# A change to a kernel

A Trainium2 kernel in raw Bass. Each change is traced through the code before it is run; then its result is given, and at the end why.

## The inputs

From the reference program:

~~~python
kernel_name = 'mk_gnn_ffn_d4_gnn_r32_24a8f5'
~~~

The reference program's inputs, by name, type and shape:

~~~text
x: float32 [3125, 256]
src: int32 [50000]
dst: int32 [50000]
edge_attr_64: float32 [50000, 64]
L0_gnn_W_fc: float32 [256, 256]
L0_gnn_W_e: float32 [64, 256]
L0_gnn_attn_h: float32 [8, 32]
L0_gnn_attn_e: float32 [8, 32]
L0_gnn_attn_t: float32 [8, 32]
L0_gnn_bias: float32 [8, 32]
L0_ffn_Wr: float32 [256, 8]
L0_ffn_br: float32 [8]
L0_ffn_W1: float32 [8, 256, 256]
L0_ffn_b1: float32 [8, 256]
L0_ffn_g1: float32 [8, 256]
L0_ffn_be1: float32 [8, 256]
L0_ffn_m1: float32 [8, 256]
L0_ffn_v1: float32 [8, 256]
L0_ffn_W2: float32 [8, 256, 256]
L0_ffn_b2: float32 [8, 256]
L0_ffn_g2: float32 [8, 256]
L0_ffn_be2: float32 [8, 256]
L0_ffn_m2: float32 [8, 256]
L0_ffn_v2: float32 [8, 256]
L0_ffn_Wo: float32 [8, 256, 256]
L0_ffn_bo: float32 [8, 256]
L1_gnn_Wq: float32 [256, 256]
L1_gnn_bq: float32 [256]
L1_gnn_Wk: float32 [256, 256]
L1_gnn_bk: float32 [256]
L1_gnn_Wv: float32 [256, 256]
L1_gnn_bv: float32 [256]
L1_gnn_Ws: float32 [256, 256]
L1_gnn_bs: float32 [256]
L1_gnn_Wl: float32 [3, 256, 256]
L1_gnn_bl: float32 [3, 256]
L1_gnn_Wr: float32 [3, 256, 256]
L1_gnn_gamma: float32 [3, 256]
L1_gnn_beta: float32 [3, 256]
L1_gnn_alpha_res: float32 []
L1_ffn_Wg: float32 [256, 8]
L1_ffn_bg: float32 [8]
L1_ffn_bias: float32 [8]
L1_ffn_W1: float32 [8, 256, 512]
L1_ffn_b1: float32 [8, 512]
L1_ffn_W2: float32 [8, 512, 256]
L1_ffn_b2: float32 [8, 256]
L2_gnn_W: float32 [256, 256]
L2_gnn_att_src: float32 [4, 64]
L2_gnn_att_dst: float32 [4, 64]
L2_gnn_bias: float32 [256]
L2_ffn_router_w: float32 [8, 256]
L2_ffn_w1: float32 [8, 256, 256]
L2_ffn_b1: float32 [8, 256]
L2_ffn_w2: float32 [8, 256, 256]
L2_ffn_b2: float32 [8, 256]
L3_gnn_W_in: float32 [256, 256]
L3_gnn_b_in: float32 [256]
L3_gnn_W_u0: float32 [320, 256]
L3_gnn_b_u0: float32 [256]
L3_gnn_W_u1: float32 [320, 256]
L3_gnn_b_u1: float32 [256]
L3_gnn_W_ro: float32 [256, 256]
L3_gnn_b_ro: float32 [256]
L3_ffn_W_fx: float32 [256, 512]
L3_ffn_b_fx: float32 [512]
L3_ffn_W_x: float32 [256, 512]
L3_ffn_b_x: float32 [512]
L3_ffn_W_slice: float32 [64, 64]
L3_ffn_b_slice: float32 [64]
L3_ffn_W_q: float32 [64, 64]
L3_ffn_W_k: float32 [64, 64]
L3_ffn_W_v: float32 [64, 64]
L3_ffn_W_out: float32 [512, 256]
L3_ffn_b_out: float32 [256]
L3_ffn_temperature: float32 [1, 8, 1, 1]
~~~

## The kernel

This version passes the check below. Parts that the changes do not touch are left out, as marked.

~~~python
from contextlib import ExitStack
import numpy as np
import concourse.bass as bass
from concourse import mybir
ALU = mybir.AluOpType
ACT = mybir.ActivationFunctionType
F32 = mybir.dt.float32
BF16 = mybir.dt.bfloat16
I32 = mybir.dt.int32
U32 = mybir.dt.uint32
AX_X = mybir.AxisListType.X
ds = bass.ds
P = 128
N = 3125
NT = -(-N // P)
NP_ = NT * P
E = 50000
D = 256
KD = D // P
EA = 64
STEPS = 416
GROUPS = 4
SPG = STEPS // GROUPS
SLOTS = STEPS * P
ROWS = -(-E // P) + 1
# ... lines 26 to 28 left out
NE = 8
CH = 5
TOK = CH * P
assert STEPS >= ROWS - 1 + NT - 1 and NT % CH == 0
# ... lines 33 to 40 stand in the diff
        self.eng, self.sem, self.at = eng, sem, start
    def then(self, ins):
        ins.then_inc(self.sem, 1)
        self.at = self.at + 1
        return ins
    def wait(self):
        self.eng.wait_ge(self.sem, self.at)
    def link(self, ins):
        self.then(ins)
        self.wait()
# ... lines 51 to 55 left out
    def sem(self, name):
        s = self.nc.alloc_semaphore(name + "_" + str(self.nc.next_id()))
        self.sems.append(s)
        return s
    def sb(self, name, shape, dt):
        return self.ctx.enter_context(self.nc.sbuf_tensor(name + "_" + str(self.nc.next_id()), shape, dt))
    def ps(self, name, shape, dt=F32):
        return self.ctx.enter_context(self.nc.psum_tensor(name + "_" + str(self.nc.next_id()), shape, dt))
# ... lines 64 to 70 left out
def edge_steps(nc, g):
    with Phase(nc) as ph:
        sb, ps, sem = ph.sb, ph.ps, ph.sem
# ... lines 74 to 77 left out
        ones = sb("ones", [P, P], F32)
# ... lines 79 to 82 left out
        rows = sb("rows", [P, 2, NT], F32)
        span = sb("span", [P, NT], F32)
        nst = sb("nst", [P, NT], F32)
        cum = sb("cum", [P, NT], F32)
        first = sb("first", [P, NT], F32)
        base = sb("base", [P, NT + 1], F32)
# ... lines 89 to 97 left out
        zero_rows = sb("zero_rows", [P, D], F32)
        cnt_ps = ps("cnt_ps", [P, NT + 1])
        loaded, consts, counted, summed, done, own, stored, gown = (
            sem(x) for x in ("loaded", "consts", "counted", "summed", "done", "own", "stored", "gown"))
        with nc.Block() as block:
            @block.sync
            def _(sp):
                sp.dma_start(dst_i[:], g.ins["dst_grid"]).then_inc(loaded, 16)
                sp.wait_ge(done, 1)
                with nc.allow_non_contiguous_dma("step tables of 4-byte elements"):
                    sp.dma_start(g.row_dram.rearrange("(g p) -> p g", g=GROUPS), g.row_b[:]).then_inc(stored, 16)
                    sp.dma_start(g.tile_dram.rearrange("(g p) -> p g", g=GROUPS), tile_i[:]).then_inc(stored, 16)
                sp.wait_ge(stored, 32)
                sp.dma_start(g.row_row[:], g.row_dram.rearrange("(a n) -> a n", a=1)).then_inc(stored, 16)
# ... lines 112 to 118 stand in the diff
                o.then(nc.gpsimd.memset(ones[:], 1.0))
                o.then(nc.gpsimd.memset(g.ident[:], 0.0))
                o.then(nc.gpsimd.memset(g.identb[:], 0.0))
# ... lines 122 to 131 left out
            def _(dve):
                o = Order(dve, own)
                v = nc.vector
                dve.wait_ge(loaded, 16)
# ... lines 136 to 166 left out
            def _(pe):
                pe.wait_ge(counted, 1)
                nc.tensor.matmul(cnt_ps[:], ones[0:ER, :], cnt[:], start=True, stop=True).then_inc(summed, 1)
def slot_tables(nc, g):
    with Phase(nc) as ph:
        sb, ps, sem = ph.sb, ph.ps, ph.sem
# ... lines 173 to 184 left out
        turned = ps("turned", [P, 2, 512])
        loaded, own, tabbed, turn, taken, sent, sames, fr, loc_out = (sem(x) for x in (
            "loaded", "own", "tabbed", "turn", "taken", "sent", "sames", "fr", "loc_out"))
# ... lines 188 to 190 left out
            def _(pool):
                for q in range(GROUPS):
                    nc.gpsimd.indirect_dma_start(
                        out=ids_i[:, q, :, :].rearrange("p c l -> p (c l)"), out_offset=None, in_=g.ins["ids"],
                        in_offset=bass.IndirectOffsetOnAxis(ap=g.row_b[:, q:q + 1], axis=0)).then_inc(loaded, 16)
# ... lines 196 to 261 left out
def by_partition(ap):
    return ap.rearrange("(k p) c -> p k c", p=P)
# ... lines 264 to 270 left out
def node_rows(nc, g, srcs, w_drams, cols, bias, sinks, ln=False, xn=None, xt=None, relu_add=None):
    S = len(srcs)
# ... lines 273 to 277 left out
        sb, ps, sem = ph.sb, ph.ps, ph.sem
        w = sb("w", [P, S, KD, max(cols, 8)], F32)
        brow = sb("brow", [P, max(cols, 8)], F32)
        rows = sb("rows", [P, 2 * CH, D], F32) if ln and xn is None else None
# ... lines 282 to 287 left out
        ps_t = ps("ps_t", [P, 4, 512])
        ps_o = ps("ps_o", [P, 4, 512])
        w_in, own, rows_set, var_set, std_set, turned, taken, multiplied, summed, evacuated, stored = (sem(x) for x in (
            "w_in", "own", "rows_set", "var_set", "std_set", "turned", "taken", "multiplied", "summed", "evacuated", "stored"))
        loads = 16 * (len(w_drams) + (1 if bias is not None else 0))
# ... lines 293 to 423 left out
def loaded(nc, engine, row, at, n, top):
    _, values = nc.values_load_multi_w_load_instructions(
        row[0:1, ds(at, n)], engines=(engine,), min_val=0, max_val=top,
        skip_runtime_bounds_check_because="the step tables are clamped to this range where they are made")
    return values
class Ring:
    def __init__(self, nc, ph, g, name, width):
        self.nc, self.g = nc, g
        self.rows = ph.sb(f"{name}_rows", [P, W, width], F32)
        self.got = [ph.sem(f"{name}_got{b}") for b in range(Q)]
    def program(self, pool, table, used, at, kept=None):
        for n in range(STEPS // Q):
            if n >= Q:
                pool.wait_ge(used, at(n - Q))
                if kept is not None:
                    pool.wait_ge(kept[n % Q], 16 * (n // Q))
            for j in range(Q):
                self.nc.gpsimd.indirect_dma_start(
                    out=self.rows[:, (n % Q) * Q + j, :], out_offset=None, in_=table,
                    in_offset=bass.IndirectOffsetOnAxis(ap=self.g.src_a[:, n * Q + j:n * Q + j + 1], axis=0)
                ).then_inc(self.got[n % Q], 16)
def edge_sum(nc, g, table, acc, extra, heads=0):
    X = extra.shape[2] if extra is not None else 0
    C = D + X
    with Phase(nc) as ph:
        sb, ps, sem = ph.sb, ph.ps, ph.sem
# ... lines 450 to 465 stand in the diff
                    b = n % Q
                    if n >= Q:
                        sp.wait_ge(msg_set, n - Q + 1)
                    sp.dma_start(ring.rows[:, b * Q:(b + 1) * Q, :].rearrange("p j d -> p (j d)"), g.slot_rows[n]
                                 ).then_inc(ring.got[b], 16)
            @block.vector
            def _(dve):
                v = nc.vector
                v.memset(acc[:, :, 0:C], 0.0).then_inc(zeroed, 1)
                v.memset(odd[:], 0.0).then_inc(zeroed, 1)
                dve.wait_ge(zeroed, 2)
                dve.sem_inc(added, 8)
                def prepare(i, b):
# ... lines 479 to 491 stand in the diff
                        n = b * Q + j
                        dve.wait_ge(summed, i * W + n + 9)
                        dve.wait_ge(added, i * W + n + 7)
                        to = (odd if j % 2 else acc)[:, ds(tiles[j], 1), 0:C].rearrange("p a c -> p (a c)")
# ... lines 496 to 507 stand in the diff
                dve.wait_ge(added, STEPS + 8)
# ... lines 509 to 520 stand in the diff
                with nc.tensor.Fori(0, LOOPS) as i:
                    for b in range(Q):
                        pe.wait_ge(sel_set, i * Q + b + 1)
                        if X:
                            pe.wait_ge(extra_set, i * Q + b + 1)
                            pe.wait_ge(msg_set, i * Q + b + 1)
                        else:
                            pe.wait_ge(ring.got[b], i * share + share)
                        for j in range(Q):
                            n = b * Q + j
                            rhs = msg[:, b % 2, j, :] if X else ring.rows[:, n, :]
                            pe.wait_ge(added, i * W + n + 1)
                            nc.tensor.matmul(ps_a[:, n % 8, 0:C], sel[:, b % 2, j, :], rhs, start=True, stop=True).then_inc(summed, 1)
def edge_logits(nc, g, table, width, node_cols, logits, value0, key0, second=None, attr_w=None, dot_scale=None):
    C = node_cols.shape[2]
    H = logits.shape[2]
    with Phase(nc) as ph:
        sb, ps, sem = ph.sb, ph.ps, ph.sem
        ring = Ring(nc, ph, g, "logit", width)
# ... lines 540 to 548 left out
        sel_set, made, read, own = (sem(x) for x in ("sel_set", "made", "read", "own"))
# ... lines 550 to 555 left out
            def _(pool):
                ring.program(pool, table, read, lambda n: n + 3, kept)
# ... lines 558 to 571 left out
            def _(act):
                for n in range(STEPS // Q):
                    b = n % Q
                    act.wait_ge(ring.got[b], (n // Q) * 64 + 64)
                    act.dma_start(g.slot_rows[n].rearrange("p (j d) -> p j d", d=D),
                                  ring.rows[:, b * Q:(b + 1) * Q, value0:value0 + D]).then_inc(kept[b], 16)
                for b in range(Q):
                    act.wait_ge(kept[b], LOOPS * 16)
# ... lines 580 to 608 left out
                def body(i, more):
                    for b in range(Q):
                        if b + 1 < Q:
                            select(i, b + 1)
                        elif more:
                            select(i + 1, 0)
                        combine(i, b)
# ... lines 616 to 636 left out
def segment_max(nc, g, logits, maxima, H):
    C = {8: 16, 4: 32, 1: 104}[H]
    CH_, L = C * H, STEPS // C
    S = L * P
    B4 = -(-L // 4)
    with Phase(nc) as ph:
        sb, ps, sem = ph.sb, ph.ps, ph.sem
# ... lines 644 to 648 left out
        through = sb("through", [CH_, 2], F32)
# ... lines 650 to 654 left out
        ps_c = ps("ps_c", [P, 512])
        ps_s = ps("ps_s", [P, 512])
        cut_in, own, laid, turned, kept, ended, lined, carried, begun, topped, back, taken = (sem(x) for x in (
            "cut_in", "own", "laid", "turned", "kept", "ended", "lined", "carried", "begun", "topped", "back", "taken"))
        with nc.Block() as block:
            @block.sync
            def _(sp):
                for c in range(C):
                    at = g.cut_slots[c * S:c * S + S + 1]
                    sp.dma_start(cut[c * H:(c + 1) * H, :], at.partition_broadcast(H)).then_inc(cut_in, 16)
                sp.wait_ge(cut_in, 16 * C)
# ... lines 666 to 734 left out
def bulk(nc, steps, loads=()):
    with Phase(nc) as ph:
        turn, loaded = ph.sem("turn"), ph.sem("loaded")
        with nc.Block() as block:
            @block.sync
            def _(sp):
                for out, in_ in loads:
                    sp.dma_start(out, in_).then_inc(loaded, 16)
                if loads:
                    sp.wait_ge(loaded, 16 * len(loads))
            @block.vector
            def _(dve):
                if loads:
                    dve.wait_ge(loaded, 16 * len(loads))
                for n, (who, make) in enumerate(steps):
                    if who == "v":
                        if n:
                            dve.wait_ge(turn, n)
                        make(nc.vector).then_inc(turn, 1)
            @block.scalar
            def _(act):
                if loads:
                    act.wait_ge(loaded, 16 * len(loads))
                for n, (who, make) in enumerate(steps):
                    if who == "a":
                        if n:
                            act.wait_ge(turn, n)
                        make(nc.scalar).then_inc(turn, 1)
def experts(nc, g, xt, hidden, w_last, b_last, wts):
    L = len(hidden)
# ... lines 765 to 773 left out
    at = {k: n for n, k in enumerate(inner)}
# ... lines 775 to 778 left out
        sb, ps, sem = ph.sb, ph.ps, ph.sem
        ws = [sb(f"w{l}", [P, NE, dims[l] // P, dims[l + 1]], F32) for l in range(L + 1)]
        hid = [sb(f"hid{l}", [P, 2, dims[l + 1] // P, TOK], F32) for l in range(L)]
        b_out = sb("b_out", [P, NE, D], F32)
        wc = sb("wc", [P, CH, NE], F32)
        part = sb("part", [P, CH, D], F32)
        shift = sb("shift", [P, CH, D], F32)
        y = sb("y", [P, CH, D], F32)
        ps_h = ps("ps_h", [P, 4, 512])
        ps_y = ps("ps_y", [P, 4, 512])
        w_in = [sem(f"w_in{e}") for e in range(NE)]
        b_in, made, shaped, made_y, added, stored, wc_in, own, shifted = (sem(x) for x in (
            "b_in", "made", "shaped", "made_y", "added", "stored", "wc_in", "own", "shifted"))
        with nc.Block() as block:
            @block.sync
            def _(sp):
                for e in range(NE):
                    for l in range(L + 1):
                        wd = hidden[l][0] if l < L else w_last
                        sp.dma_start(ws[l][:, e, :, :], by_partition(wd[e])).then_inc(w_in[e], 16)
                for e in range(NE):
                    sp.dma_start(b_out[:, e, :], b_last[e].partition_broadcast(P)).then_inc(b_in, 16)
                for e in range(NE):
                    sp.wait_ge(w_in[e], 16 * (L + 1))
# ... lines 803 to 894 left out
            def _(sp):
                for to, of in pairs:
                    sp.dma_start(to, of).then_inc(out, 16)
                sp.wait_ge(out, 16 * len(pairs))
# ... lines 899 to 902 left out
        sb = ph.sb
# ... lines 904 to 926 left out
        edge_sum(nc, g, None, acc, logits, heads=8)
        bias = sb("bias", [P, D], F32)
# ... lines 929 to 939 left out
    bc = lambda a: a.unsqueeze(2).broadcast_to([P, NT, NE])
# ... lines 941 to 946 left out
def ffn0(nc, g):
    with Phase(nc) as ph:
        sb = ph.sb
        xt = sb("xt", [P, KD, NP_], F32)
        w = sb("w", [P, NT, NE], F32)
        top, tot = sb("top", [P, NT], F32), sb("tot", [P, NT], F32)
        vec = [sb(f"vec{q}", [P, 5, NE, KD], F32) for q in range(2)]
        node_rows(nc, g, [g.x], [(g.ins["L0_ffn_Wr"], 0, 0)], NE, g.ins["L0_ffn_br"], [(0, NE, w, None)], ln=True, xt=xt)
        steps = softmax8(w[:], top[:], tot[:])
# ... lines 956 to 962 left out
                      ("v", lambda v, b=b, ga=ga: v.tensor_mul(b, b, ga)),
                      ("v", lambda v, b=b, be=be: v.tensor_add(b, b, be))]
        bulk(nc, steps, loads=[(vec[q][:], (g.ins["L0_ffn_vec1"], g.ins["L0_ffn_vec2"])[q]) for q in range(2)])
# ... lines 966 to 978 stand in the diff
        steps = [("v", lambda v: v.tensor_copy(iota[:], g.lane[:, 0:NE]))]
        for r in rows:
            steps.append(("v", lambda v, r=r: v.tensor_tensor(w[:], w[:], across(r[:]), ALU.add)))
        def largest(of, top, hot):
            return [("v", lambda v: v.tensor_reduce(top[:], of, AX_X, ALU.max)),
                    ("v", lambda v: v.tensor_tensor(eq[:], of, bc(top[:]), ALU.is_lt)),
                    ("v", lambda v: v.tensor_scalar(eq[:], eq[:], 100.0, None, ALU.mult)),
                    ("v", lambda v: v.tensor_tensor(eq[:], eq[:], across(iota[:]), ALU.add)),
                    ("v", lambda v: v.tensor_reduce(idx[:], eq[:], AX_X, ALU.min)),
                    ("v", lambda v: v.tensor_tensor(hot[:], across(iota[:]), bc(idx[:]), ALU.is_equal))]
# ... lines 989 to 1004 stand in the diff
        h = sb("h", [P, NT, D], F32)
        acc = sb("acc", [P, NT, AC], F32)
        extra = sb("extra", [P, STEPS, 2], F32)
        with Phase(nc) as p2:
# ... lines 1009 to 1011 left out
            with Phase(nc) as p3:
                k = p3.sb("k", [P, NT, D], F32)
                v_ = acc[:, :, 0:D]
                node_rows(nc, g, [g.x], [(g.ins["L1_gnn_Wq"], 0, 0), (g.ins["L1_gnn_Wk"], 0, D), (g.ins["L1_gnn_Wv"], 0, 2 * D), (g.ins["L1_gnn_Ws"], 0, 3 * D)],
                          4 * D, g.ins["L1_gnn_b"], [(0, D, q, None), (D, 2 * D, k, g.tab_kv[:, 0:D]), (2 * D, 3 * D, v_, g.tab_kv[:, D:2 * D]), (3 * D, 4 * D, h, None)],
                          ln=True)
# ... lines 1018 to 1022 left out
        edge_sum(nc, g, None, acc, extra, heads=1)
# ... lines 1024 to 1029 left out
        rows = lambda a: a.unsqueeze(1).broadcast_to([P, NT, D])
        bulk(nc, [("v", lambda v: v.tensor_scalar(den, den, 1e-20, None, ALU.max)),
# ... lines 1032 to 1040 left out
             loads=[(al[:, 0:1], row_bc(g.ins["L1_gnn_alpha_res"])), (gam[:].rearrange("p l d -> p (l d)"), row_bc(g.ins["L1_gnn_gamma"])),
# ... lines 1042 to 1049 left out
                      ("v", lambda v: v.tensor_scalar(h[:], h[:], al[:, 1:2], None, ALU.mult)),
                      ("v", lambda v: v.scalar_tensor_tensor(h[:], z[:], al[:, 0:1], h[:], ALU.mult, ALU.add)),
                      ("v", lambda v: v.tensor_scalar(h[:], h[:], 0.0, None, ALU.max))])
        bulk(nc, [("v", lambda v: v.tensor_add(g.x[:], g.x[:], h[:]))])
# ... lines 1054 to 1066 stand in the diff
        hw = sb("hw", [P, NT, D], F32)
        cols = sb("cols", [P, NT, 8], F32)
        a_s = sb("a_s", [P, NT, 4], F32)
        extra = sb("extra", [P, STEPS, 9], F32)
        adst, loop = cols[:, :, 0:4], cols[:, :, 4:8]
        with Phase(nc) as p2:
# ... lines 1073 to 1075 left out
            bulk(nc, head_dots(hw[:], ats[:], tmp[:], a_s[:], 4) + head_dots(hw[:], atd[:], tmp[:], adst, 4) + [
                ("v", lambda v: v.tensor_add(loop, a_s[:], adst)),
                ("v", lambda v: v.scalar_tensor_tensor(loop, loop, 0.2, loop, ALU.mult, ALU.max))],
                loads=[(ats[:], row_bc(g.ins["L2_gnn_att_src"])), (atd[:], row_bc(g.ins["L2_gnn_att_dst"]))])
# ... lines 1080 to 1093 left out
        edge_sum(nc, g, None, acc, extra, heads=4)
        bias = sb("bias", [P, D], F32)
        none = sb("none", [P, NT, 1], F32)
        feat, den, shf, has = acc[:, :, 0:D], acc[:, :, D:D + 4], acc[:, :, D + 4:D + 8], acc[:, :, D + 8:D + 9]
        own = lambda a: a.rearrange("p t (h d) -> p t h d", h=4)
        wide = lambda a: a.unsqueeze(3).broadcast_to([P, NT, 4, 64])
        end = sb("end", [P, NT, 1], F32)
        bulk(nc, [("v", lambda v: v.tensor_scalar(none[:], has, 0.5, None, ALU.is_lt)),
# ... lines 1102 to 1112 left out
                  ("v", lambda v: v.tensor_tensor(own(feat), own(feat), wide(den), ALU.mult)),
                  ("v", lambda v: v.tensor_add(g.x[:], g.x[:], feat)),
                  ("v", lambda v: v.tensor_tensor(g.x[:], g.x[:], bias[:].unsqueeze(1).broadcast_to([P, NT, D]), ALU.add))],
             loads=[(bias[:], row_bc(g.ins["L2_gnn_bias"]))])
# ... lines 1117 to 1130 stand in the diff
        ring = Ring(nc, ph, g, "max", D)
        w = sb("w", [EA, D], F32)
        att = sb("att", [EA, W, P], F32)
        same = sb("same", [P, Q, GP], BF16)
        msg = sb("msg", [P, W, D], F32)
        run = sb("run", [P, Q, KD, GP], F32)
        back = sb("back", [P, W, D], F32)
        ps_e = ps("ps_e", [P, 2, 512])
        ps_t = ps("ps_t", [P, 2, KD, 512])
# ... lines 1140 to 1142 left out
        stored = [sem(f"stored{b}") for b in range(Q)]
        w_in, zeroed, made, mixed, turned, ran, returned, taken = (sem(x) for x in (
            "w_in", "zeroed", "made", "mixed", "turned", "ran", "returned", "taken"))
        with nc.Block() as block:
            @block.gpsimd
            def _(pool):
                ring.program(pool, table, mixed, lambda n: 2 * n + 4)
            @block.sync
            def _(sp):
                sp.dma_start(w[:], w_dram).then_inc(w_in, 16)
# ... lines 1153 to 1177 left out
                def turn(i, b):
                    pe.wait_ge(ran, i * 8 + 2 * b + 6)
                    pe.wait_ge(mixed, i * 8 + 2 * b + 4)
                    for c in range(KD):
                        for j in range(Q):
                            ins = t.transpose(ps_t[:, b % 2, c, j * P:(j + 1) * P], msg[:, b * Q + j, c * P:(c + 1) * P], g.ident[:])
                        ins.then_inc(turned, 1)
# ... lines 1185 to 1266 left out
        sb, sem = ph.sb, ph.sem
        top = sb("top", [P, NT, D], F32)
        found = [sem(f"found{q}") for q in range(CH)]
        added = sem("added")
        with nc.Block() as block:
            @block.gpsimd
            def _(pool):
                for n in range(NT):
                    nc.gpsimd.indirect_dma_start(
                        out=top[:, n, :], out_offset=None, in_=g.seg_rows,
                        in_offset=bass.IndirectOffsetOnAxis(ap=g.seg_end[:, n:n + 1], axis=0)).then_inc(found[n // CH], 16)
            @block.vector
            def _(dve):
                for q in range(CH):
                    dve.wait_ge(found[q], CH * 16)
                    at = hv[:, q * CH:(q + 1) * CH, :]
                    nc.vector.tensor_tensor(at, at, top[:, q * CH:(q + 1) * CH, :], ALU.add).then_inc(added, 1)
def gnn3(nc, g):
    with Phase(nc) as ph:
        sb = ph.sb
# ... lines 1287 to 1293 left out
def ffn3(nc, g):
    H, G, C = 8, 64, 64
    M = H // 2
    HF = TOK // 2
    with Phase(nc) as ph:
        sb = ph.sb
# ... lines 1300 to 1310 left out
    sb = ph.sb
    xt = sb("xt", [P, KD, NP_], F32)
# ... lines 1313 to 1318 left out
    node_rows(nc, g, [g.x], [], 0, None, [], ln=True, xt=xt)
    with Phase(nc) as p2:
        made, zed = p2.sem("made"), p2.sem("zed")
        with nc.Block() as block:
            @block.gpsimd
            def _(pool):
                nc.gpsimd.memset(wsl[:], 0.0).then_inc(zed, 1)
                nc.gpsimd.memset(tok[:], 0.0).then_inc(zed, 1)
                nc.gpsimd.iota(real[:], [[P, NT]], 0, 1, allow_small_or_imprecise_dtypes=True).then_inc(made, 1)
# ... lines 1328 to 1336 left out
        sb, ps, sem = p2.sb, p2.ps, p2.sem
# ... lines 1338 to 1342 left out
        top, tot = sb("top", [P, 2, H], F32), sb("tot", [P, 2, H], F32)
# ... lines 1344 to 1347 left out
        ps_t = ps("ps_t", [P, 1, 512])
        ps_s = ps("ps_s", [P, 2, 512])
        ones, xc_in, mid, midded, lmade, lread, zset, eset, wset, fmade, fset, tmade, ttaken, smade, sread, own = (
            sem(x) for x in ("ones", "xc_in", "mid", "midded", "lmade", "lread", "zset", "eset", "wset", "fmade", "fset",
                             "tmade", "ttaken", "smade", "sread", "own"))
# ... lines 1353 to 1460 left out
    sb, ps, sem = ph.sb, ph.ps, ph.sem
# ... lines 1462 to 1468 left out
    at = sb("at", [G, H, G], F32)
    att = sb("att", [G, H, G], F32)
    top, tot = sb("top", [G, H], F32), sb("tot", [G, H], F32)
    ost = sb("ost", [C, H, P], F32)
    pss = [ps(f"ps{n}", [P, 512]) for n in range(8)]
    w_in, own, pe_own = sem("w_in"), sem("own"), sem("pe_own")
    flat = lambda a: a.rearrange("p h g -> p (h g)")
    with nc.Block() as block:
        @block.sync
        def _(sp):
            for t, s_ in ((wq[:], g.ins["L3_ffn_W_q"]), (wk[:], g.ins["L3_ffn_W_k"]), (wv[:], g.ins["L3_ffn_W_v"]),
                          (wout[:], g.ins["L3_ffn_W_out"].rearrange("(h c) d -> c h d", c=C))):
                sp.dma_start(t, s_).then_inc(w_in, 16)
            sp.wait_ge(w_in, 64)
# ... lines 1483 to 1519 left out
        def _(act):
            act.wait_ge(own, 12)
            nc.scalar.activation(at[:], at[:], ACT.Exp).then_inc(own, 1)
# ... lines 1523 to 1554 left out
def slices_out(nc, g, ph, wt, mix, M):
    sb, ps, sem = ph.sb, ph.ps, ph.sem
    wc = sb("wc", [P, M, TOK], F32)
    bias = sb("bias", [P, D], F32)
    ps_o = ps("ps_o", [P, 4, 512])
    b_in, laid, made, added, biased = (sem(x) for x in ("b_in", "laid", "made", "added", "biased"))
    with nc.Block() as block:
        @block.sync
        def _(sp):
            sp.dma_start(bias[:], row_bc(g.ins["L3_ffn_b_out"])).then_inc(b_in, 16)
            sp.wait_ge(b_in, 16)
        @block.scalar
        def _(act):
            with nc.scalar.Fori(0, NT // CH) as i:
                act.wait_ge(made, i * CH)
                nc.scalar.activation(wc[:], wt[:, :, ds(i * TOK, TOK)], ACT.Copy).then_inc(laid, 1)
        @block.tensor
        def _(pe):
            with nc.tensor.Fori(0, NT // CH) as i:
                pe.wait_ge(laid, i + 1)
                for t in range(CH):
                    pe.wait_ge(added, i * CH + max(t - 3, 0))
                    for m in range(M):
                        ins = nc.tensor.matmul(ps_o[:, t % 4, 0:D], wc[:, m, t * P:(t + 1) * P], mix[:, m, :],
                                               start=m == 0, stop=m == M - 1)
                    ins.then_inc(made, 1)
        @block.vector
        def _(dve):
# ... lines 1583 to 1586 left out
            with nc.vector.Fori(0, NT // CH) as i:
                for t in range(CH):
                    dve.wait_ge(made, i * CH + t + 1)
                    xs = g.x[:, ds(i * CH + t, 1), :].rearrange("p a d -> p (a d)")
                    v.tensor_tensor(xs, xs, ps_o[:, t % 4, 0:D], ALU.add).then_inc(added, 1)
STAGES = [gnn0, ffn0, gnn1, ffn1, gnn2, ffn2, gnn3, ffn3]
def build(nc, ins, out, first=0, last=8):
    g = Net()
    g.ins = ins
    def dram(name, shape, dt=F32):
        return nc.dram_tensor(name, shape, dt, kind="Internal").ap()
    with ExitStack() as ctx:
        def sb(name, shape, dt=F32):
            return ctx.enter_context(nc.sbuf_tensor(name, shape, dt))
# ... lines 1601 to 1605 left out
        g.cut_slots = dram("cut_slots", [SLOTS + 1], BF16)
        g.tab = dram("tab", [NP_, D])
        g.seg_rows = dram("seg_rows", [SLOTS + P, D])
        g.tab_kv = dram("tab_kv", [NP_, 2 * D])
# ... lines 1610 to 1615 stand in the diff
        g.slot1 = sb("slot1", [P, STEPS])
        g.pidx = sb("pidx", [P, 1])
        g.seg_end = sb("seg_end", [P, NT], I32)
        g.row_row = sb("row_row", [1, STEPS], I32)
# ... lines 1620 to 1624 left out
        g.loc_a = sb("loc_a", [P, STEPS])
# ... lines 1626 to 1633 left out
                def _(sp):
                    sp.dma_start(g.x[:], tile_rows(g.ins["x_in"])).then_inc(xin, 16)
                    sp.wait_ge(xin, 16)
# ... lines 1637 to 1674 left out
    ins = {k[3:]: nc.dram_tensor(k, a.shape, mybir.dt.from_np(a.dtype), kind="ExternalInput").ap()
           for k, a in arrays.items()}
# ... lines 1677 to 1680 left out
~~~

## The check

Each version is built for the chip and then run in the instruction-level simulator with its race detector on. The run must end, and the outputs must be finite and agree with the reference within bounds. A version can fail by a data race, a semaphore race, a deadlock, NaN or inf, wrong values, a read of memory that it has not written, or a refusal by the build. The simulator fills memory that was never written with NaN and refuses most reads of bytes that still belong to an earlier tile.

## Change 1, to the kernel above

~~~diff
--- before.py
+++ after.py
@@ -33,8 +33,10 @@
 AC = 272
 W = 16
 Q = 4
+ES = 57
 LOOPS = STEPS // W
 GP = Q * P
+assert ES >= (2 * NP_ + NE * (P - 1)) // P and ES % 3 == 0
 assert STEPS % W == 0 and W == 4 * Q
 class Order:
     def __init__(self, eng, sem, start=0):
@@ -112,7 +114,9 @@
                 sp.dma_start(g.tile_row[:], g.tile_dram.rearrange("(a n) -> a n", a=1)).then_inc(stored, 16)
                 sp.wait_ge(consts, 2)
                 sp.dma_start(g.seg_rows[SLOTS:SLOTS + P, :], zero_rows[:]).then_inc(stored, 16)
-                sp.wait_ge(stored, 80)
+                for n in range(ES):
+                    sp.dma_start(g.moe_x[n * P:(n + 1) * P, :], zero_rows[:]).then_inc(stored, 16)
+                sp.wait_ge(stored, 80 + 16 * ES)
             @block.gpsimd
             def _(pool):
                 o = Order(pool, gown)
@@ -450,16 +454,26 @@
         ring = Ring(nc, ph, g, "edge", D)
         odd = sb("odd", [P, NT, C], F32)
         sel = sb("sel", [P, 2, Q, P], F32)
+        far = sb("far", [P, 2, Q, P], F32) if X else None
         msg = sb("msg", [P, 2, Q, C], F32) if X else None
         ps_a = ps("ps_a", [P, 8, 512])
-        zeroed, sel_set, extra_set, msg_set, summed, added = (sem(x) for x in (
-            "zeroed", "sel_set", "extra_set", "msg_set", "summed", "added"))
+        zeroed, sel_set, extra_set, msg_set, summed, added, far_set = (sem(x) for x in (
+            "zeroed", "sel_set", "extra_set", "msg_set", "summed", "added", "far_set"))
         share = 16 if table is None else 64
         with nc.Block() as block:
             @block.gpsimd
             def _(pool):
                 if table is not None:
                     ring.program(pool, table, summed, lambda n: n * Q + Q + 8)
+                for n in range(STEPS // Q if table is None else 0):
+                    b = n % Q
+                    pool.wait_ge(ring.got[b], (n // Q) * share + share)
+                    pool.wait_ge(summed, n * Q + 4)
+                    nc.gpsimd.tensor_tensor(
+                        msg[:, b % 2, :, 0:D].rearrange("p j (h d) -> p j h d", h=heads),
+                        ring.rows[:, b * Q:(b + 1) * Q, :].rearrange("p j (h d) -> p j h d", h=heads),
+                        extra[:, n * Q:n * Q + Q, 0:heads].unsqueeze(3).broadcast_to([P, Q, heads, D // heads]),
+                        ALU.mult).then_inc(msg_set, 1)
             @block.sync
             def _(sp):
                 for n in range(STEPS // Q if table is None else 0):
@@ -479,13 +493,6 @@
                     at = ds(i * W + b * Q, Q)
                     v.tensor_tensor(sel[:, b % 2, :, :], g.lane[:].unsqueeze(1).broadcast_to([P, Q, P]),
                                     g.loc_a[:, at].unsqueeze(2).broadcast_to([P, Q, P]), ALU.is_equal).then_inc(sel_set, 1)
-                    if X:
-                        dve.wait_ge(ring.got[b], i * share + share)
-                        v.tensor_tensor(
-                            msg[:, b % 2, :, 0:D].rearrange("p j (h d) -> p j h d", h=heads),
-                            ring.rows[:, b * Q:(b + 1) * Q, :].rearrange("p j (h d) -> p j h d", h=heads),
-                            extra[:, at, 0:heads].unsqueeze(3).broadcast_to([P, Q, heads, D // heads]),
-                            ALU.mult).then_inc(msg_set, 1)
                 def add(i, b):
                     tiles = loaded(nc, mybir.EngineType.DVE, g.tile_row, i * W + b * Q, Q, NT - 1)
                     for j in range(Q):
@@ -496,12 +503,14 @@
                         v.tensor_tensor(to, to, ps_a[:, n % 8, 0:C], ALU.add).then_inc(added, 1)
                 def body(i, more):
                     for b in range(Q):
-                        if b + 1 < Q:
-                            prepare(i, b + 1)
-                        elif more:
-                            prepare(i + 1, 0)
+                        if not X:
+                            if b + 1 < Q:
+                                prepare(i, b + 1)
+                            elif more:
+                                prepare(i + 1, 0)
                         add(i, b)
-                prepare(0, 0)
+                if not X:
+                    prepare(0, 0)
                 with nc.vector.Fori(0, LOOPS - 1) as i:
                     body(i, True)
                 body(LOOPS - 1, False)
@@ -509,12 +518,22 @@
                 v.tensor_tensor(acc[:, :, 0:C], acc[:, :, 0:C], odd[:], ALU.add).then_inc(zeroed, 1)
             @block.scalar
             def _(act):
+                def measure(n):
+                    if n >= 2:
+                        act.wait_ge(sel_set, n - 1)
+                    for j in range(Q):
+                        ins = nc.scalar.activation(far[:, n % 2, j, :], g.lane[:], ACT.Abs, scale=-1.0,
+                                                   bias=g.loc_a[:, n * Q + j:n * Q + j + 1])
+                    ins.then_inc(far_set, 1)
                 if X:
-                    with nc.scalar.Fori(0, LOOPS) as i:
-                        for b in range(Q):
-                            act.wait_ge(summed, i * W + b * Q + 4)
-                            nc.scalar.activation(msg[:, b % 2, :, D:C], extra[:, ds(i * W + b * Q, Q), :],
-                                                 ACT.Copy).then_inc(extra_set, 1)
+                    measure(0)
+                    for n in range(STEPS // Q):
+                        if n + 1 < STEPS // Q:
+                            measure(n + 1)
+                        act.wait_ge(summed, n * Q + 4)
+                        nc.scalar.activation(msg[:, n % 2, :, D:C], extra[:, n * Q:n * Q + Q, :], ACT.Copy).then_inc(extra_set, 1)
+                        act.wait_ge(far_set, n + 1)
+                        nc.scalar.activation(sel[:, n % 2, :, :], far[:, n % 2, :, :], ACT.Relu, scale=-1.0, bias=1.0).then_inc(sel_set, 1)
             @block.tensor
             def _(pe):
                 pe.sem_inc(summed, 8)
@@ -966,13 +985,12 @@
         experts(nc, g, xt, [(g.ins["L0_ffn_W1"], ACT.Relu, vec[0][:, 1, :, :], vec[0][:, 0, :, :]),
                             (g.ins["L0_ffn_W2"], ACT.Relu, vec[1][:, 1, :, :], vec[1][:, 0, :, :])],
                 g.ins["L0_ffn_Wo"], g.ins["L0_ffn_bo"], w)
-def top2(nc, g, w, bias_rows=()):
+def top2(nc, g, w, oh, oh2, w0, w1, bias_rows=()):
     with Phase(nc) as ph:
         sb = ph.sb
         iota = sb("iota", [P, NE], F32)
-        eq, oh, rest = (sb(n, [P, NT, NE], F32) for n in ("eq", "oh", "rest"))
-        oh2 = sb("oh2", [P, NT, NE], F32)
-        m1, m2, idx, w0 = (sb(n, [P, NT], F32) for n in ("m1", "m2", "idx", "w0"))
+        eq, rest = (sb(n, [P, NT, NE], F32) for n in ("eq", "rest"))
+        m1, idx = (sb(n, [P, NT], F32) for n in ("m1", "idx"))
         rows = [sb(f"row{n}", [P, NE], F32) for n in range(len(bias_rows))]
         bc = lambda a: a.unsqueeze(2).broadcast_to([P, NT, NE])
         across = lambda a: a.unsqueeze(1).broadcast_to([P, NT, NE])
@@ -989,16 +1007,242 @@
         steps += largest(w[:], m1, oh)
         steps += [("v", lambda v: v.tensor_scalar(rest[:], oh[:], -BIG, None, ALU.mult)),
                   ("v", lambda v: v.tensor_tensor(rest[:], rest[:], w[:], ALU.add))]
-        steps += largest(rest[:], m2, oh2)
-        steps += [("v", lambda v: v.tensor_sub(m2[:], m2[:], m1[:])),
-                  ("a", lambda a: a.activation(m2[:], m2[:], ACT.Exp)),
-                  ("v", lambda v: v.tensor_scalar(w0[:], m2[:], 1.0, None, ALU.add)),
+        steps += largest(rest[:], w1, oh2)
+        steps += [("v", lambda v: v.tensor_sub(w1[:], w1[:], m1[:])),
+                  ("a", lambda a: a.activation(w1[:], w1[:], ACT.Exp)),
+                  ("v", lambda v: v.tensor_scalar(w0[:], w1[:], 1.0, None, ALU.add)),
                   ("v", lambda v: v.reciprocal(w0[:], w0[:])),
-                  ("v", lambda v: v.tensor_mul(m2[:], m2[:], w0[:])),
-                  ("v", lambda v: v.tensor_tensor(oh[:], oh[:], bc(w0[:]), ALU.mult)),
-                  ("v", lambda v: v.tensor_tensor(oh2[:], oh2[:], bc(m2[:]), ALU.mult)),
-                  ("v", lambda v: v.tensor_add(w[:], oh[:], oh2[:]))]
+                  ("v", lambda v: v.tensor_mul(w1[:], w1[:], w0[:]))]
         bulk(nc, steps, loads=[(r[:], row_bc(d)) for r, d in zip(rows, bias_rows)])
+def assign_slots(nc, g, oh, oh2, slot, eid):
+    with Phase(nc) as ph:
+        sb, ps, sem = ph.sb, ph.ps, ph.sem
+        before, ones = sb("before", [P, P], F32), sb("ones", [P, P], F32)
+        picked = sb("picked", [P, NT, NE], F32)
+        keep, tot, cum = (sb(n, [P, NE, NT], F32) for n in ("keep", "tot", "cum"))
+        many_i = sb("many_i", [P, NE], I32)
+        many, end, base = (sb(n, [P, NE], F32) for n in ("many", "end", "base"))
+        place, part = (sb(n, [P, NT, NE], F32) for n in ("place", "part"))
+        slot_f = sb("slot_f", [P, 2, NT], F32)
+        past = sb("past", [1, ES + 3, NE], F32)
+        eid_f = sb("eid_f", [1, ES + 3], F32)
+        ps_r, ps_c = ps("ps_r", [P, 512]), ps("ps_c", [P, 512])
+        own, chosen, counted = sem("own"), sem("chosen"), sem("counted")
+        flat = lambda a: a.rearrange("p a b -> p (a b)")
+        with nc.Block() as block:
+            @block.vector
+            def _(dve):
+                v = nc.vector
+                o = Order(dve, own)
+                o.then(v.tensor_scalar(before[:], g.lane[:], g.pidx[:], None, ALU.is_gt))
+                o.then(v.memset(ones[:], 1.0))
+                o.link(v.tensor_add(picked[:], oh[:], oh2[:]))
+                dve.sem_inc(chosen, 1)
+                o.link(v.memset(keep[:], 1.0))
+                o.link(v.memset(keep[:, :, 0:1], 0.0))
+                dve.wait_ge(counted, 1)
+                o.link(v.tensor_copy(tot[:], ps_c[:, 0:NT * NE].rearrange("p (t e) -> p e t", e=NE)))
+                o.link(v.tensor_tensor_scan(flat(cum[:]), flat(keep[:]), flat(tot[:]), 0.0, ALU.mult, ALU.add))
+                o.then(v.tensor_sub(tot[:], cum[:], tot[:]))
+                o.link(v.tensor_scalar(many_i[:], cum[:, :, NT - 1], float(P - 1), None, ALU.add))
+                o.link(v.tensor_scalar(many_i[:], many_i[:], 7, None, ALU.arith_shift_right))
+                o.link(v.tensor_copy(many[:], many_i[:]))
+                o.link(v.tensor_tensor_scan(end[:], ones[:, 0:NE], many[:], 0.0, ALU.mult, ALU.add))
+                o.then(v.tensor_sub(base[:], end[:], many[:]))
+                o.link(v.tensor_tensor(past[:], end[0:1, :].unsqueeze(1).broadcast_to([1, ES + 3, NE]),
+                                       g.lane[0:1, 0:ES + 3].unsqueeze(2).broadcast_to([1, ES + 3, NE]), ALU.is_le))
+                o.then(v.tensor_reduce(eid_f[:], past[:], AX_X, ALU.add))
+                o.link(v.scalar_tensor_tensor(cum[:], base[:].unsqueeze(2).broadcast_to([P, NE, NT]), float(P), tot[:], ALU.mult, ALU.add))
+                o.then(v.tensor_scalar(eid[:], eid_f[:], float(NE - 1), None, ALU.min))
+                o.link(v.tensor_tensor(place[:], ps_r[:, 0:NT * NE].rearrange("p (t e) -> p t e", e=NE),
+                                       cum[:].rearrange("p e t -> p t e"), ALU.add))
+                for c, hot in enumerate((oh, oh2)):
+                    o.link(v.tensor_tensor(part[:], place[:], hot[:], ALU.mult))
+                    o.link(v.tensor_reduce(slot_f[:, c, :], part[:], AX_X, ALU.add))
+                o.then(v.tensor_copy(slot[:], slot_f[:]))
+            @block.tensor
+            def _(pe):
+                pe.wait_ge(chosen, 1)
+                nc.tensor.matmul(ps_c[:, 0:NT * NE], ones[:], picked[:].rearrange("p t e -> p (t e)"), start=True, stop=True)
+                nc.tensor.matmul(ps_r[:, 0:NT * NE], before[:], picked[:].rearrange("p t e -> p (t e)"), start=True, stop=True
+                                 ).then_inc(counted, 1)
+def routed_experts(nc, g, xn, w_first, func, b1, w_last, b_last, slot, eid, w0, w1, skip=False):
+    F = w_first.shape[2]
+    M = F // P
+    R = 3
+    with Phase(nc) as ph:
+        sb, ps, sem = ph.sb, ph.ps, ph.sem
+        wf = sb("wf", [P, R, KD, F], F32)
+        wl = sb("wl", [P, NE, M, D], F32)
+        b_out = sb("b_out", [P, NE, D], F32)
+        xs = sb("xs", [P, R, D], F32)
+        xs_t = sb("xs_t", [P, R, KD, P], F32)
+        hid = sb("hid", [P, R, M, P], F32)
+        y = sb("y", [P, R, D], F32)
+        back = sb("back", [P, CH, 2, D], F32)
+        ps_t = ps("ps_t", [P, R, 512])
+        ps_h = ps("ps_h", [P, R, 512])
+        ps_y = ps("ps_y", [P, 2, 512])
+        xs_in = [sem(f"xs_in{b}") for b in range(R)]
+        wf_in = [sem(f"wf_in{b}") for b in range(R)]
+        out = [sem(f"out{b}") for b in range(R)]
+        found = [sem(f"found{b}") for b in range(CH)]
+        w_in, placed, turned, taken, made, shaped, made_y, added, mixed = (sem(x) for x in (
+            "w_in", "placed", "turned", "taken", "made", "shaped", "made_y", "added", "mixed"))
+        LOADS = 16 * (2 * NE + 1)
+        def at(i, j):
+            return (i, j) if j < R else (i + 1, j - R)
+        with nc.Block() as block:
+            @block.gpsimd
+            def _(pool):
+                for c in range(2):
+                    for t in range(NT):
+                        nc.gpsimd.indirect_dma_start(
+                            out=g.moe_x, out_offset=bass.IndirectOffsetOnAxis(ap=slot[:, c, t:t + 1], axis=0),
+                            in_=xn[:, t, :], in_offset=None).then_inc(placed, 16)
+                for b in range(R):
+                    pool.wait_ge(out[b], 16 * (ES // R))
+                for t in range(NT):
+                    if t >= CH:
+                        pool.wait_ge(mixed, 2 * (t - CH) + 4)
+                    for c in range(2):
+                        nc.gpsimd.indirect_dma_start(
+                            out=back[:, t % CH, c, :], out_offset=None, in_=g.moe_y,
+                            in_offset=bass.IndirectOffsetOnAxis(ap=slot[:, c, t:t + 1], axis=0)).then_inc(found[t % CH], 16)
+            @block.sync
+            def _(sp):
+                for e in range(NE):
+                    sp.dma_start(wl[:, e, :, :], by_partition(w_last[e])).then_inc(w_in, 16)
+                for e in range(NE):
+                    sp.dma_start(b_out[:, e, :], b_last[e].partition_broadcast(P)).then_inc(w_in, 16)
+                sp.dma_start(b1[0], b1[1]).then_inc(w_in, 16)
+                sp.wait_ge(w_in, LOADS)
+                sp.wait_ge(placed, 16 * 2 * NT)
+                def load(i, j):
+                    sp.dma_start(xs[:, j, :], g.moe_x[ds((i * R + j) * P, P), :]).then_inc(xs_in[j], 16)
+                def load_first(j, e):
+                    sp.dma_start(wf[:, j, :, :], w_first[ds(e, 1), :, :].rearrange("a (k p) c -> p (a k) c", p=P)).then_inc(wf_in[j], 16)
+                es = loaded(nc, mybir.EngineType.SP, eid, 0, R, NE - 1)
+                for j in range(R):
+                    load(0, j)
+                    load_first(j, es[j])
+                with nc.sync.Fori(0, ES // R - 1) as i:
+                    es = loaded(nc, mybir.EngineType.SP, eid, i * R + R, R, NE - 1)
+                    for j in range(R):
+                        sp.wait_ge(turned, i * R + j + 1)
+                        load(i + 1, j)
+                        sp.wait_ge(made, i * R + j + 1 + R)
+                        load_first(j, es[j])
+                        sp.wait_ge(added, i * R + j + 1 + R)
+                        sp.dma_start(g.moe_y[ds((i * R + j) * P, P), :], y[:, j, :]).then_inc(out[j], 16)
+                for j in range(R):
+                    n = ES - R + j
+                    sp.wait_ge(added, n + 1 + R)
+                    sp.dma_start(g.moe_y[n * P:(n + 1) * P, :], y[:, j, :]).then_inc(out[j], 16)
+                for b in range(R):
+                    sp.wait_ge(out[b], 16 * (ES // R))
+            @block.tensor
+            def _(pe):
+                pe.sem_inc(made, R)
+                pe.sem_inc(made_y, R)
+                def turn(i, j):
+                    i, j = at(i, j)
+                    pe.wait_ge(xs_in[j], i * 16 + 16)
+                    pe.wait_ge(taken, i * R + j + 1)
+                    for k in range(KD):
+                        ins = nc.tensor.transpose(ps_t[:, j, k * P:(k + 1) * P], xs[:, j, k * P:(k + 1) * P], g.ident[:])
+                    ins.then_inc(turned, 1)
+                def first(i, j):
+                    i, j = at(i, j)
+                    pe.wait_ge(wf_in[j], i * 16 + 16)
+                    pe.wait_ge(taken, i * R + j + 1 + R)
+                    pe.wait_ge(shaped, i * R + j + 1)
+                    for m in range(M):
+                        for k in range(KD):
+                            ins = nc.tensor.matmul(ps_h[:, j, m * P:(m + 1) * P],
+                                                   wf[:, j, k, m * P:(m + 1) * P],
+                                                   xs_t[:, j, k, :], start=k == 0, stop=k == KD - 1)
+                    ins.then_inc(made, 1)
+                def last(i, j, e):
+                    pe.wait_ge(shaped, i * R + j + 1 + R)
+                    pe.wait_ge(added, i * R + j + 1 + (2, 0, 1)[j])
+                    for m in range(M):
+                        ins = nc.tensor.matmul(ps_y[:, j % 2, 0:D], hid[:, j, m, :],
+                                               wl[:, ds(e, 1), m, :].rearrange("p a c -> p (a c)"), start=m == 0, stop=m == M - 1)
+                    ins.then_inc(made_y, 1)
+                def body(i, more):
+                    es = loaded(nc, mybir.EngineType.PE, eid, i * R, R, NE - 1)
+                    for j in range(R):
+                        if more or j + 2 < R:
+                            turn(i, j + 2)
+                        if more or j + 1 < R:
+                            first(i, j + 1)
+                        last(i, j, es[j])
+                pe.wait_ge(w_in, LOADS)
+                turn(0, 0)
+                turn(0, 1)
+                first(0, 0)
+                with nc.tensor.Fori(0, ES // R - 1) as i:
+                    body(i, True)
+                body(ES // R - 1, False)
+            @block.scalar
+            def _(act):
+                a = nc.scalar
+                act.sem_inc(taken, R)
+                act.sem_inc(shaped, R)
+                def take(i, j):
+                    i, j = at(i, j)
+                    act.wait_ge(turned, i * R + j + 1)
+                    act.wait_ge(made, i * R + j + 1)
+                    a.activation(xs_t[:, j, :, :].rearrange("p k n -> p (k n)"), ps_t[:, j, 0:D], ACT.Copy).then_inc(taken, 1)
+                def shape(i, j, e):
+                    i, j = at(i, j)
+                    act.wait_ge(made, i * R + j + 1 + R)
+                    act.wait_ge(made_y, i * R + j + 1)
+                    for m in range(M):
+                        ins = a.activation(hid[:, j, m, :], ps_h[:, j, m * P:(m + 1) * P], func,
+                                           bias=b1[0][:, ds(e, 1), m:m + 1].rearrange("p a c -> p (a c)"))
+                    ins.then_inc(shaped, 1)
+                def body(i, more):
+                    es = loaded(nc, mybir.EngineType.Activation, eid, i * R, R + 1, NE - 1)
+                    for j in range(R):
+                        if more or j + 2 < R:
+                            take(i, j + 2)
+                        if more or j + 1 < R:
+                            shape(i, j + 1, es[j + 1])
+                act.wait_ge(w_in, LOADS)
+                take(0, 0)
+                take(0, 1)
+                shape(0, 0, loaded(nc, mybir.EngineType.Activation, eid, 0, 1, NE - 1)[0])
+                with nc.scalar.Fori(0, ES // R - 1) as i:
+                    body(i, True)
+                body(ES // R - 1, False)
+            @block.vector
+            def _(dve):
+                v = nc.vector
+                dve.sem_inc(added, R)
+                if skip:
+                    dve.wait_ge(placed, 16 * 2 * NT)
+                    v.tensor_add(g.x[:], g.x[:], xn[:]).then_inc(mixed, 1)
+                    dve.wait_ge(mixed, 1)
+                    dve.sem_inc(mixed, 1)
+                else:
+                    dve.sem_inc(mixed, 2)
+                dve.wait_ge(w_in, LOADS)
+                with nc.vector.Fori(0, ES // R) as i:
+                    es = loaded(nc, mybir.EngineType.DVE, eid, i * R, R, NE - 1)
+                    for j in range(R):
+                        dve.wait_ge(made_y, i * R + j + 1 + R)
+                        dve.wait_ge(out[j], i * 16)
+                        v.tensor_tensor(y[:, j, :], ps_y[:, j % 2, 0:D], b_out[:, ds(es[j], 1), :].rearrange("p a c -> p (a c)"),
+                                        ALU.add).then_inc(added, 1)
+                for t in range(NT):
+                    dve.wait_ge(found[t % CH], 32 * (t // CH) + 32)
+                    for c, by in enumerate((w0, w1)):
+                        if c:
+                            dve.wait_ge(mixed, 2 * t + 3)
+                        v.scalar_tensor_tensor(g.x[:, t, :], back[:, t % CH, c, :], by[:, t:t + 1], g.x[:, t, :], ALU.mult, ALU.add
+                                               ).then_inc(mixed, 1)
 def gnn1(nc, g):
     with Phase(nc) as ph:
         sb = ph.sb
@@ -1054,13 +1298,16 @@
 def ffn1(nc, g):
     with Phase(nc) as ph:
         sb = ph.sb
-        xt = sb("xt", [P, KD, NP_], F32)
-        w = sb("w", [P, NT, NE], F32)
         b1 = sb("b1", [P, NE, 4], F32)
-        node_rows(nc, g, [g.x], [(g.ins["L1_ffn_Wg"], 0, 0)], NE, None, [(0, NE, w, None)], ln=True, xt=xt)
-        top2(nc, g, w, (g.ins["L1_ffn_bg"], g.ins["L1_ffn_bias"]))
-        bulk(nc, [("v", lambda v: v.tensor_copy(b1[:], b1[:]))], loads=[(b1[:], g.ins["L1_ffn_b1"])])
-        experts(nc, g, xt, [(g.ins["L1_ffn_W1"], ACT.Relu, None, b1)], g.ins["L1_ffn_W2"], g.ins["L1_ffn_b2"], w)
+        xn = sb("xn", [P, NT, D], F32)
+        w, oh, oh2 = (sb(n, [P, NT, NE], F32) for n in ("w", "oh", "oh2"))
+        w0, w1 = sb("w0", [P, NT], F32), sb("w1", [P, NT], F32)
+        slot, eid = sb("slot", [P, 2, NT], I32), sb("eid", [1, ES + 3], I32)
+        node_rows(nc, g, [g.x], [(g.ins["L1_ffn_Wg"], 0, 0)], NE, None, [(0, NE, w, None)], ln=True, xn=xn)
+        top2(nc, g, w, oh, oh2, w0, w1, (g.ins["L1_ffn_bg"], g.ins["L1_ffn_bias"]))
+        assign_slots(nc, g, oh, oh2, slot, eid)
+        routed_experts(nc, g, xn, g.ins["L1_ffn_W1"], ACT.Relu, (b1[:], g.ins["L1_ffn_b1"]), g.ins["L1_ffn_W2"], g.ins["L1_ffn_b2"],
+                       slot, eid, w0, w1)
 def gnn2(nc, g):
     with Phase(nc) as ph:
         sb = ph.sb
@@ -1117,14 +1364,16 @@
 def ffn2(nc, g):
     with Phase(nc) as ph:
         sb = ph.sb
-        xt = sb("xt", [P, KD, NP_], F32)
-        w = sb("w", [P, NT, NE], F32)
         b1 = sb("b1", [P, NE, KD], F32)
         xn = sb("xn", [P, NT, D], F32)
-        node_rows(nc, g, [g.x], [(g.ins["L2_ffn_router_w"], 0, 0)], NE, None, [(0, NE, w, None)], ln=True, xt=xt, xn=xn)
-        top2(nc, g, w)
-        bulk(nc, [("v", lambda v: v.tensor_add(g.x[:], g.x[:], xn[:]))], loads=[(b1[:], g.ins["L2_ffn_b1"])])
-        experts(nc, g, xt, [(g.ins["L2_ffn_w1"], ACT.Gelu, None, b1)], g.ins["L2_ffn_w2"], g.ins["L2_ffn_b2"], w)
+        w, oh, oh2 = (sb(n, [P, NT, NE], F32) for n in ("w", "oh", "oh2"))
+        w0, w1 = sb("w0", [P, NT], F32), sb("w1", [P, NT], F32)
+        slot, eid = sb("slot", [P, 2, NT], I32), sb("eid", [1, ES + 3], I32)
+        node_rows(nc, g, [g.x], [(g.ins["L2_ffn_router_w"], 0, 0)], NE, None, [(0, NE, w, None)], ln=True, xn=xn)
+        top2(nc, g, w, oh, oh2, w0, w1)
+        assign_slots(nc, g, oh, oh2, slot, eid)
+        routed_experts(nc, g, xn, g.ins["L2_ffn_w1"], ACT.Gelu, (b1[:], g.ins["L2_ffn_b1"]), g.ins["L2_ffn_w2"], g.ins["L2_ffn_b2"],
+                       slot, eid, w0, w1, skip=True)
 def edge_max(nc, g, table, w_dram, hv):
     with Phase(nc) as ph:
         sb, ps, sem = ph.sb, ph.ps, ph.sem
@@ -1610,6 +1859,8 @@
         g.tab8 = dram("tab8", [NP_, D + 8])
         g.tab4 = dram("tab4", [NP_, D + 4])
         g.slot_rows = dram("slot_rows", [STEPS // Q, P, Q * D])
+        g.moe_x = dram("moe_x", [ES * P, D])
+        g.moe_y = dram("moe_y", [ES * P, D])
         g.ident = sb("ident", [P, P])
         g.identb = sb("identb", [P, P], BF16)
         g.lane = sb("lane", [P, P])
~~~

### Trace

1. Hunks in diff order.
 - Constants: `ES = 57` and its assert.
 - `edge_steps`: 57 zero stores into DRAM `moe_x`, and the `stored` target.
 - `edge_sum`: new `far` tile and `far_set`. The product into `msg` moves from the vector engine to gpsimd, and the selector `sel` moves to scalar when `X`.
 - `top2`: results go to caller tiles `oh, oh2, w0, w1`.
 - `assign_slots`: two PSUM banks, outputs `slot` and `eid`.
 - `routed_experts`: rings of 3 in SBUF, 3+3+2 PSUM banks, 23 semaphores.
 - `ffn1`, `ffn2`: call these. `build`: DRAM `moe_x`, `moe_y`.

2. Sizes. NT = 25, NP_ = 3200. The assert compares 57 with (6400 + 8·127)//128 = 7416//128 = 57, and 57 % 3 = 0. The sum of rounded-up expert blocks cannot exceed 57, so every slot is below 57·128 = 7296, the row count of `moe_x`. Out-of-bounds scatter is excluded.

3. `stored` in `edge_steps`. Earlier stores are row_dram, tile_dram, row_row, tile_row and seg_rows: 80. The 57 new ones give 80 + 912, the awaited value. `zero_rows` is covered by `sp.wait_ge(consts, 2)`, which already guarded the seg_rows store. All of `moe_x` is finite before any scatter, so padding slots feed no NaN.

4. `edge_sum`, gpsimd product. `summed` starts at 8. Block n writes `msg[:, n % 2]` after `summed >= 4n+4`, which is 4n−4 matmuls, exactly blocks 0 to n−2. For n = 0 the value 4 is met by `sem_inc(summed, 8)`. Input `ring.rows` slot n%4 is covered by `got[b] >= (n//4)*16+16`. SP overwrites that slot after `msg_set >= n-3`, which the product of block n−4 reaches. For n = 103, b = 3: got 25·16+16 = 416, the 26th load. Operands are all SBUF, with three free dims, so gpsimd's lack of a PSUM port does not matter.

5. `edge_sum`, scalar selector. `measure(n)` writes `far[n%2]` after `sel_set >= n-1`, meaning the Relu of block n−2 has read it. The Relu waits `far_set >= n+1`. Could that be met before all four Abs instructions finish? The increment is on the fourth; the Trainium skill's PSUM page states that ScalarE queues are strict FIFO. `sel[n%2]` is overwritten after `summed >= 4n+4`, the same threshold as `msg`. Value: relu(1 − |loc − lane|) on integers is the equality mask. The unused-slot value of `loc_a` still gives zero off the lane range. `prepare` stays only for `not X`, so `sel_set` has one incrementing engine, and the vector engine's remaining waits on `summed` and `added` are intact.

6. PE side. It waits `sel_set`, `extra_set` and `msg_set` at block+1. Each is incremented once per block by one engine. `far` adds 2·4·128·4 = 4096 bytes per partition; the total cannot be formed from the visible lines.

7. `top2`. `largest(rest[:], w1, oh2)` puts the second maximum in `w1`; then subtract m1, exp, w0 = 1/(1+e), w1 = e·w0. These are the same weights as before, with the masks left unscaled. Every step waits on `turn`.

8. `assign_slots` arithmetic. `before[p,m]` is 1 for m > p, so as a stationary operand it gives a count over smaller p: an exclusive rank. The ones matmul gives per-tile totals. The scan with `keep` zero at t = 0 restarts for each expert; subtracting `tot` makes it exclusive. (count+127)>>7 gives blocks, `end` is the inclusive scan, and base·128 + tile prefix + rank is unique per (node, expert). Since `oh` and `oh2` choose different experts, no destination row repeats. `past` counts experts with end ≤ s, the owner of block s; entries past the end are clamped to 7.

9. `assign_slots` order. `tot` is rewritten with `o.then` while the next instruction reads only `cum`; that following `link` waits for both. `eid_f` is produced with `then`, and the `cum` link covers it before `eid`. `part` is reused after links. `sem_inc(chosen)` follows a `link`, so `picked`, `ones` and `before` are complete. `counted` is on the second matmul, and the tensor engine page states that matmuls complete in program order. One PSUM input appears in `place`, with `cum` from SBUF.

10. Routed pipeline, rings. Let n = 3i+j; `made`, `made_y`, `taken`, `shaped`, `added` start at 3.
 - `turn(n)`: `taken >= n+1`, so take(n−3) is done with bank j.
 - `take(n)`: `made >= n+1`, so first(n−3) is done with `xs_t`.
 - `first(n)`: `shaped >= n+1`, so shape(n−3) is done with `ps_h`.
 - `shape(n)`: `made_y >= n+1`, so last(n−3) is done with `hid`.
 - `load(i+1,j)` follows `turned >= n+1`, and `load_first` follows `made >= n+4`. The y overwrite follows `out[j] >= 16i`.

11. Does `ps_y[:, j % 2]` collide, since blocks use banks 0,1,0,0,1,0? For j = 0 the last user is n−1: needed `added` is 3+n, and the wait is n+1+2. For j = 1 the last user is n−3: needed n+1, offset 0. For j = 2 it is n−2: needed n+2, offset 1. All three match the tuple `(2, 0, 1)`, so the bank conflict is ruled out. Total banks 3+3+2 = 8 of 2 KiB. In `ps_h` the m groups run one after another in a bank, so a later start clears bits of finished sums only.

12. Deadlock by hand. PE: turn0, turn1, first0, then turn2, first1, last0. ACT: take0, take1, shape0, take2, shape1. SP preloads 0 to 2; at n = 0 it waits turned 1, made 4, added 4, all reachable without block 3. turn3 needs xs of block 3, loaded at SP step 0 before its `made` wait. A middle trip n = 28: turn30 needs SP step 27, which needs added(26), from last26 issued earlier. At i = 18 the guards run turn56 and first55, first56, without turn57. No cycle.

13. Dynamic indices. SP reads eid up to 17·3+3+2 = 56; ACT reads R+1 entries, up to 57, inside the 60 allocated. `"a (k p) c -> p (a k) c"` has a = 1 and merges. Could the register-offset `bias` in `shape` be refused, while `measure` is unrolled with static biases? The Trainium skill says bias may be a per-partition pointer but does not say whether its address may come from a register. This stays open as a build risk.

14. Scatter and gather. Fifty scatters write distinct rows, and SP waits `placed >= 800`, the full total. All 57 blocks of `moe_y` are stored: 18+1 per `out[b]`, 304 awaited by gpsimd before gathers. Gather t reuses `back` after `mixed >= 2(t-5)+4`, i.e. both sums of t−5 plus the initial 2. The vector engine waits `found >= 32*(t//5)+32`; each next pair is issued only after that. The second add waits `2t+3`, the first one's completion. The skip path waits for its own add before raising `mixed` to 2. Whether the detector treats an indirect write as the whole of `g.moe_x` is not visible; the actual rows are disjoint.

15. Space in `ffn1`: wf 12288, wl 32768, b_out 8192, xs 3072, xs_t 3072, hid 6144, y 3072, back 10240, about 77 KiB beside `xn` 25600 and `g.x` 25600. That is well clear, and the large `xt` is gone.

16. Forecast. No traced access ends in a fault. The riskiest new access is the two-bank `ps_y` under a ring of three, closed by `pe.wait_ge(added, i * R + j + 1 + (2, 0, 1)[j])`. Remaining doubt is the register-addressed bias and the detector's view of the scatters. A pass is expected.

Verdict before the run: it passes the check (chance of passing: 77 in 100).

### Result

The version passed the check. It also gave the right result on a Trainium2 chip.

## Why change 1 passed

A near version failed with a data race:

~~~text
PsumBankConflict: PSUM bank conflict (core 0): PE WRITE(ps_t_21147) and the earlier Activation READ(ps_t_21147) both use PSUM bank 0, partitions 0-31, and nothing orders them: the earlier instruction is Activation instruction #2067 and engine PE is only synchronized with Activation instructions through #2066.
Prior Instruction I-21999 : ACT Activation wait:S[made_21168]>=1 out=[dt.float32@xs_t_21143_set:[[768, 128], [1, 256]]] in=[dt.float32@ps_t_21147_set:[[1024, 128], [1, 256]], 0, 1, 0] func=ActivationFunctionType.Copy  update:S[taken_21167]++1
[cut]
~~~

From that version to this one:

~~~diff
--- before.py
+++ after.py
@@ -1081,7 +1081,7 @@
         y = sb("y", [P, R, D], F32)
         back = sb("back", [P, CH, 2, D], F32)
-        ps_t = ps("ps_t", [P, 4, 256])
+        ps_t = ps("ps_t", [P, R, 512])
         ps_h = ps("ps_h", [P, R, 512])
-        ps_y = ps("ps_y", [P, 4, 256])
+        ps_y = ps("ps_y", [P, 2, 512])
         xs_in = [sem(f"xs_in{b}") for b in range(R)]
         wf_in = [sem(f"wf_in{b}") for b in range(R)]
@@ -1105,5 +1105,5 @@
                 for t in range(NT):
                     if t >= CH:
-                        pool.wait_ge(mixed, 2 * (t - CH) + 2)
+                        pool.wait_ge(mixed, 2 * (t - CH) + 4)
                     for c in range(2):
                         nc.gpsimd.indirect_dma_start(
@@ -1166,7 +1166,7 @@
                 def last(i, j, e):
                     pe.wait_ge(shaped, i * R + j + 1 + R)
-                    pe.wait_ge(added, i * R + j + 1)
+                    pe.wait_ge(added, i * R + j + 1 + (2, 0, 1)[j])
                     for m in range(M):
-                        ins = nc.tensor.matmul(ps_y[:, j, :], hid[:, j, m, :],
+                        ins = nc.tensor.matmul(ps_y[:, j % 2, 0:D], hid[:, j, m, :],
                                                wl[:, ds(e, 1), m, :].rearrange("p a c -> p (a c)"), start=m == 0, stop=m == M - 1)
                     ins.then_inc(made_y, 1)
@@ -1195,5 +1195,5 @@
                     act.wait_ge(turned, i * R + j + 1)
                     act.wait_ge(made, i * R + j + 1)
-                    a.activation(xs_t[:, j, :, :].rearrange("p k n -> p (k n)"), ps_t[:, j, :], ACT.Copy).then_inc(taken, 1)
+                    a.activation(xs_t[:, j, :, :].rearrange("p k n -> p (k n)"), ps_t[:, j, 0:D], ACT.Copy).then_inc(taken, 1)
                 def shape(i, j, e):
                     i, j = at(i, j)
@@ -1235,5 +1235,5 @@
                         dve.wait_ge(made_y, i * R + j + 1 + R)
                         dve.wait_ge(out[j], i * 16)
-                        v.tensor_tensor(y[:, j, :], ps_y[:, j, :], b_out[:, ds(es[j], 1), :].rearrange("p a c -> p (a c)"),
+                        v.tensor_tensor(y[:, j, :], ps_y[:, j % 2, 0:D], b_out[:, ds(es[j], 1), :].rearrange("p a c -> p (a c)"),
                                         ALU.add).then_inc(added, 1)
                 for t in range(NT):
~~~

The riskiest place is PSUM sharing in `routed_experts`. For the PSUM slot, `turn` waits only `pe.wait_ge(taken, i * R + j + 1)`, which proves that the copy of block n−3 has left the same slot. It says nothing about the newest copy out of a neighbouring slot, so with this wait each slot needs its own bank.

`ps_t = ps("ps_t", [P, R, 512])` gives each slot 2048 bytes, one bank. The near version's `[P, 4, 256]` gives 1024 bytes, so slots 0 and 1 share bank 0. The message shows an Activation read of `ps_t` waiting `made` >= 1, which is `take(0, 0)`, with PE not synchronised to it. The PE write is likely `turn(0, 1)`: its wait for `taken` >= 2 is already met by `act.sem_inc(taken, R)`, which sets 3. The message does not name that write.

The deciding rule comes from the message and from the Trainium skill's PSUM page: two engines must be ordered per bank and quadrant, even on disjoint columns.

`ps_y` has only two banks for three ring positions, so it needs the wait `(2, 0, 1)[j]`. The previous users of the bank are blocks n−1, n−3 and n−2. With `added` starting at 3, the required counts are n+3, n+1 and n+2, which are exactly the waits. The old `ps_y` layout failing by itself was not run.

The trace in hindsight. The forecast was right. Steps 10 and 11 decided the PSUM part: separate `ps_t` banks and the recounted `added` offsets close that risk, although the final step names only `ps_y` as riskiest. Step 7's "Every step waits on `turn`" is too wide, since the `if n:` in `bulk` gives the first step no such wait, and that step has none before it. Step 5's unused-slot value of `loc_a` rests on left-out lines, as does step 3's cover of `zero_rows` by `consts`. The result settles step 13's doubt about the register-addressed bias and step 14's doubt about how the detector treats the indirect scatters in this kernel. The chip run was right as well.

To carry over. When a PSUM ring feeds another engine, compute the bytes per slot. If two slots share a bank and quadrant, or two ring positions reuse one, the wait must cover the other engine's last use of that bank and quadrant, not only of that slot.
